# A change to a kernel

A Trainium2 kernel in raw Bass. Each change is traced through the code before it is run; then its result is given, and at the end why.

## The inputs

From the reference program:

~~~python
kernel_name = 'mk_xattn_ffn_d1_seqx_r4_45d182'
~~~

The reference program's inputs, by name, type and shape:

~~~text
x: float32 [32, 128, 256]
ctx_2048: float32 [32, 128, 512]
mask_BxS2_fk1: float32 [32, 128]
L0_xattn_W_src: float32 [512, 512]
L0_xattn_b_src: float32 [512]
L0_xattn_W_tgt: float32 [256, 256]
L0_xattn_b_tgt: float32 [256]
L0_xattn_W_out: float32 [256, 512]
L0_xattn_b_out: float32 [256]
L0_ffn_w1_w: float32 [1024, 256]
L0_ffn_w1_s: float32 [1024]
L0_ffn_w2_w: float32 [1024, 256]
L0_ffn_w2_s: float32 [1024]
L0_ffn_h1_w: float32 [1024, 1024]
L0_ffn_h1_s: float32 [1024]
L0_ffn_h2_w: float32 [1024, 1024]
L0_ffn_h2_s: float32 [1024]
L0_ffn_w3_w: float32 [256, 1024]
L0_ffn_w3_s: float32 [256]
~~~

## The kernel

This version passes the check below. Parts that the changes do not touch are left out, as marked.

~~~python
import numpy as np
import concourse.bass as bass
from concourse import mybir
from contextlib import ExitStack
F32, F32R, I32 = mybir.dt.float32, mybir.dt.float32r, mybir.dt.int32
U16, BF16 = mybir.dt.uint16, mybir.dt.bfloat16
ALU, ACT, AX = mybir.AluOpType, mybir.ActivationFunctionType, mybir.AxisListType
P = 128
B, D, DC, HID = 32, 256, 512, 1024
HEADS, DH = 8, 32
NB = 2
T = NB * P
TILES = B // NB
KD, KC, KH = D // P, DC // P, HID // P
ROWS = P // DH
SCALE = 1.0 / float(np.sqrt(DH))
EPS = 1e-5
CH = 1024
CHUNKS = 2 * KD + 2 * KH + KH * D // CH
EARLY = 2 * KD
WARM = 10
PAD = 8
MASKED = -3.0e38
PER = dict(
# ... lines 25 to 33 left out
def program(nc, x, ctxT, mask_row, mask_col, wsT, wvT, wtT, woT, b_cols, b_v, b_out, w1T, w2T, h1T, h2T,
            w3T, s_cols, s3, out):
    st = ExitStack()
    with st:
        def sb(name, shape, dt=F32):
            return st.enter_context(nc.sbuf_tensor(name, shape, dt))
        def with_raw(name, k, m):
            at_byte = -(-nc.sbuf_base // 32) * 32
            rounded = sb(name, [P, k, m], F32R)
            return rounded, nc.alloc_sbuf_tensor_at(name + "_raw", [P, k, m], F32, offset=at_byte)
# ... lines 44 to 48 left out
        WK, WV = sb("WK", [P, KC, D]), sb("WV", [P, KC, D])
        WQ, WO = sb("WQ", [P, KD, D]), sb("WO", [P, 2 * KD, D])
# ... lines 51 to 67 left out
        vb, v = sb("vb", [P, NB, D]), sb("v", [P, NB, D])
# ... lines 69 to 72 left out
        p_dram = [nc.dram_tensor(f"p_dram{j}", (ROWS, P, HEADS * DH), F32, kind="Internal").ap() for j in range(NB)]
# ... lines 74 to 77 left out
        x2h, x2l = sb("x2h", [P, KD, T], F32R), sb("x2l", [P, KD, T], F32R)
        hAh, hAl = sb("hAh", [P, KH, T], F32R), sb("hAl", [P, KH, T], F32R)
        hBh, tile1_home = with_raw("hBh", KH, T)
        hBl, mrow_home = with_raw("hBl", KH, T)
        g, sil = sb("g", [P, 2, 2, T]), sb("sil", [P, 4, T])
        y = sb("y", [P, NB, D])
# ... lines 84 to 86 left out
        def cT_of(a):
            return cT_1 if isinstance(a, int) and a == 1 else cT[:]
        def x_of(a):
            return x_in_1 if isinstance(a, int) and a == 1 else x_in[:]
        def mrow_of(a):
            return mrow_1 if isinstance(a, int) and a == 1 else mrow[:]
        F = [st.enter_context(nc.psum_tensor(f"F{i}", [P, 2, T], F32)) for i in range(2)]
        G = [st.enter_context(nc.psum_tensor(f"G{i}", [P, 2 * T], F32)) for i in range(2)]
        S = st.enter_context(nc.psum_tensor("S", [P, ROWS, NB, KD, P], F32))
        def s_bank(r):
            return S[:, r].rearrange("p j c s -> p (j c s)")
        def f_bank(i):
            return F[i][:].rearrange("p h t -> p (h t)")
        p_banks = [[s_bank(0), s_bank(1)], [f_bank(0), f_bank(1)]]
        tail_banks = [s_bank(2), s_bank(3)]
        o_banks = [G[0][:], s_bank(0)]
        def xt_bank(a):
            return f_bank(0) if isinstance(a, int) and a == 1 else G[0][:]
        def q_bank(a):
            return f_bank(1) if isinstance(a, int) and a == 1 else G[0][:]
        def v_bank(a):
            return f_bank(0) if isinstance(a, int) and a == 0 else G[1][:]
        def gate_banks(q):
            if q % 2:
                return F[0][:], F[1][:]
            return G[0][:].rearrange("p (h t) -> p h t", h=2), G[1][:].rearrange("p (h t) -> p h t", h=2)
        def sem(name):
            return st.enter_context(nc.semaphore(name))
        x_loaded = sem("x_loaded")
        x_loaded_1 = sem("x_loaded_1")
        ctx_loaded = sem("ctx_loaded")
# ... lines 118 to 135 left out
        qT_ready = sem("qT_ready")
        vb_ready = sem("vb_ready")
        v_ready = sem("v_ready")
        scores_done = sem("scores_done")
# ... lines 140 to 165 left out
        g_ready = sem("g_ready")
# ... lines 167 to 181 left out
        bv_loaded = sem("bv_loaded")
# ... lines 183 to 194 left out
        flag_ready = sem("flag_ready")
        stats_seen = sem("stats_seen")
        def at(name, tile, k):
            value = tile * PER[name] + k
            return max(value, 0) if isinstance(value, int) else value
        big = ((w1T, W1_raw, W1), (w2T, W2_raw, W2), (h1T, H1_raw, H1), (h2T, H2_raw, H2), (w3T, W3_raw, W3))
        chunks = [(src[:, k:k + CH // W.shape[2], :], raw[:, k:k + CH // W.shape[2], :], W[:, k:k + CH // W.shape[2], :])
                  for src, raw, W in big for k in range(0, W.shape[1], CH // W.shape[2])]
        assert len(chunks) == CHUNKS
        on_act = [0, 1, 2, 3, 4, 5, 10, 11, 12, 13, 14, 15, 16, 17, 20, 21]
        on_dve = [6, 7, 18, 19]
        on_pool = [8, 9]
        def wait_x(engine, a):
            if isinstance(a, int) and a == 1:
                engine.wait_ge(x_loaded_1, 16)
            else:
                engine.wait_ge(x_loaded, 16 if isinstance(a, int) and a == 0 else at("x_loaded", a - 1, 16))
        def wait_ctx(engine, a):
            if isinstance(a, int) and a == 1:
                engine.wait_ge(ctx_loaded_1, 16)
            else:
                engine.wait_ge(ctx_loaded, 16 if isinstance(a, int) and a == 0 else at("ctx_loaded", a - 1, 16))
        def wait_mrow(engine, a):
            if isinstance(a, int) and a == 1:
                engine.wait_ge(mrow_loaded_1, 16)
            else:
                engine.wait_ge(mrow_loaded, 16 if isinstance(a, int) and a == 0 else at("mrow_loaded", a - 1, 16))
        def low_halves(n):
            return chunks[n][1].bitcast(U16).rearrange("p k (m two) -> p (k m) two", two=2)[:, :, 0]
        block = st.enter_context(nc.Block())
        @block.sync
        def _(sp):
            def load_ctx(m):
                sp.wait_ge(v_done, at("v_done", m - 1, 1))
                sp.dma_start(cT[:], ctxT[bass.ds(m, 1)].rearrange("o p n -> (o p) n")).then_inc(ctx_loaded, 16)
            def load_mask_row(m):
                last = 0 if isinstance(m, int) and m == 2 else m - 1
                sp.wait_ge(kT_ready, at("kT_ready", last, 2))
                sp.wait_ge(qT_ready, at("qT_ready", last, 2))
                sp.wait_ge(mask_bias_ready, at("mask_bias_ready", last, 1))
                sp.dma_start(mrow[:], mask_row[bass.ds(m, 1)].broadcast_to([P, T])).then_inc(mrow_loaded, 16)
            def load_mask_col(m):
                sp.wait_ge(v_ready, at("v_ready", m - 1, 2))
                sp.dma_start(mcol[:], mask_col[bass.ds(m, 1)].rearrange("o p n -> (o p) n")).then_inc(mcol_loaded, 16)
            def load_x(m):
                last = 0 if isinstance(m, int) and m == 2 else m - 1
                sp.wait_ge(xn_ready, at("xn_ready", last, 2))
                sp.wait_ge(xb_ready, at("xb_ready", last, 2))
                sp.dma_start(x_in[:], x[bass.ds(m, 1)].rearrange("o p n -> (o p) n")).then_inc(x_loaded, 16)
            def turn_p(a, j):
                sp.wait_ge(pb_ready, at("pb_ready", a - 1, j + 1))
                sp.dma_start(p_dram[j].rearrange("s p n -> p s n"), pb[j][:]).then_inc(p_written[j], 16)
                sp.wait_ge(p_written[j], at("p_written", a - 1, 16))
                for s in range(ROWS):
                    sp.dma_start(pr[j][s * DH:(s + 1) * DH].rearrange("p r c s -> p (r c s)").rearrange("p (t n) -> p t n", t=ROWS),
                                 p_dram[j][s].rearrange("(t a) n -> a t n", a=DH)).then_inc(p_loaded[j], 16)
            def store(f):
                for j in range(NB):
                    sp.wait_ge(y_ready, at("y_ready", f, j + 1))
                    sp.dma_start(out[bass.ds(f * NB + j, 1)].rearrange("o p n -> (o p) n"),
                                 y[:, j, :]).then_inc(stored[j], 16)
            def tile(f, a, m):
                if m is not None:
                    load_ctx(m)
                    load_mask_row(m)
                if a is not None:
                    turn_p(a, 0)
                    turn_p(a, 1)
                if m is not None:
                    load_mask_col(m)
                    load_x(m)
                store(f)
            def load_chunks(ns):
                for n in ns:
                    src, raw, _ = chunks[n]
                    sp.dma_start(raw, src).then_inc(chunk_loaded[n], 16)
# ... lines 271 to 307 left out
            with sp.Else():
                sp.wait_ge(chunk_cast, EARLY + KH)
                sp.wait_ge(up_done, at("up_done", 0, 4))
                sp.wait_ge(raw_loaded, 32)
# ... lines 312 to 317 left out
            tile(0, 1, 3)
            with sp.Fori(1, TILES - 3) as i:
                tile(i, i + 1, i + 3)
            tile(TILES - 3, TILES - 2, None)
            tile(TILES - 2, TILES - 1, None)
            tile(TILES - 1, None, None)
            for j in range(NB):
                sp.wait_ge(stored[j], at("stored", TILES, 0))
        @block.tensor
        def _(pe):
            mm = nc.tensor.matmul
            def transposes_x(a):
                pe.wait_ge(xn_ready, at("xn_ready", a, 2))
                if isinstance(a, int) and a == 1:
                    pe.wait_ge(ptA_ready, 2)
                elif not isinstance(a, int) or a > 1:
                    pe.wait_ge(sil_ready, at("sil_ready", a - 2, KH - 2))
                for j in range(NB):
                    for c in range(KD):
                        ins = nc.tensor.transpose(xt_bank(a)[:, c * T + j * P:c * T + (j + 1) * P],
                                                  xn[:, j, c * P:(c + 1) * P], ident[:])
                ins.then_inc(xt_done, 1)
            def project_k(a, c):
                pe.wait_ge(wk_loaded, 16)
                wait_ctx(pe, a)
                if isinstance(a, int) and a == 1:
                    pe.wait_ge(kT_ready, at("kT_ready", 0, 2))
                elif not isinstance(a, int) or a > 1:
                    pe.wait_ge(g_ready, at("g_ready", a - 2, KH - 2))
                    if isinstance(a, int) and a == 2:
                        pe.wait_ge(vb_ready, at("vb_ready", 1, 1))
                for k in range(KC):
                    ins = mm(G[1][:, c * T:(c + 1) * T], WK[:, k, c * P:(c + 1) * P], cT_of(a)[:, k, :],
                             start=k == 0, stop=k == KC - 1)
                ins.then_inc(k_done, 1)
            def project_q(a):
                pe.wait_ge(xnT_ready, at("xnT_ready", a, 1))
                pe.wait_ge(wq_loaded, 16)
                if isinstance(a, int) and a == 1:
                    pe.wait_ge(ptV_ready, 2)
                for c in range(KD):
                    for k in range(KD):
                        ins = mm(q_bank(a)[:, c * T:(c + 1) * T], WQ[:, k, c * P:(c + 1) * P], xnT[:, k, :],
                                 start=k == 0, stop=k == KD - 1)
                ins.then_inc(q_done, 1)
            def project_v(a):
                pe.wait_ge(wv_loaded, 16)
                wait_ctx(pe, a)
                if not isinstance(a, int) or a > 0:
                    pe.wait_ge(kT_ready, at("kT_ready", a, 2))
                if isinstance(a, int) and a == 1:
                    pe.wait_ge(g_ready, at("g_ready", 0, KH - 2))
                for j in range(NB):
                    for k in range(KC):
                        ins = mm(v_bank(a)[:, j * D:(j + 1) * D], cT_of(a)[:, k, j * P:(j + 1) * P], WV[:, k, :],
                                 start=k == 0, stop=k == KC - 1)
                ins.then_inc(v_done, 1)
            def scores(a):
                pe.wait_ge(qT_ready, at("qT_ready", a, 2))
                pe.wait_ge(masked, at("masked", a - 1, 2))
                if isinstance(a, int) and a == 1:
                    pe.wait_ge(x2_ready, at("x2_ready", 0, 2))
                for c in range(KD):
                    pe.wait_ge(kT_ready, at("kT_ready", a, c + 1))
                    for j in range(NB):
                        for r in range(ROWS):
                            rows = slice(r * DH, (r + 1) * DH)
                            ins = mm(S[:, r, j, c, :], qT[rows, c, j * P:(j + 1) * P],
                                     kT[rows, c, j * P:(j + 1) * P], start=True, stop=True)
                ins.then_inc(scores_done, 1)
            def transpose_p_0(j):
                pe.wait_ge(probs_ready, at("probs_ready", 0, j + 1))
                if j == 0:
                    pe.wait_ge(masked, at("masked", 0, 2))
                else:
                    pe.wait_ge(v_ready, at("v_ready", 0, 2))
                for c in range(KD):
                    for r in range(ROWS):
                        ins = nc.tensor.transpose(p_banks[j][c][:, r * P:(r + 1) * P], pr[j][:, r, c, :], ident[:])
                    ins.then_inc(pt_done, 1)
            def attend_0(j):
                pe.wait_ge(v_ready, at("v_ready", 0, 2))
                pe.wait_ge(ptA_ready, j + 1)
                pe.wait_ge(ptV_ready, j + 1)
                for c in range(KD):
                    for r in range(ROWS):
                        h = c * ROWS + r
                        ins = mm(tail_banks[j][r * DH:(r + 1) * DH, c * P:(c + 1) * P], v[:, j, h * DH:(h + 1) * DH],
                                 pr[j][:, r, c, :], start=True, stop=True)
                ins.then_inc(av_done, 1)
            def out_proj_x_0(j):
                pe.wait_ge(xnO_ready, at("xnO_ready", 0, 1))
                pe.wait_ge(wo_loaded, 16)
                if j == 0:
                    pe.wait_ge(qT_ready, at("qT_ready", 0, 2))
                else:
                    pe.wait_ge(ptA_ready, 1)
                for k in range(KD):
                    mm(o_banks[j][:, 0:D], xnO[:, k, j * P:(j + 1) * P], WO[:, k, :], start=k == 0, stop=False)
            def out_proj_u_0(j):
                pe.wait_ge(upd_ready, at("upd_ready", 0, j + 1))
                for k in range(KD):
                    ins = mm(o_banks[j][:, 0:D], upd[:, j, k, :], WO[:, KD + k, :], start=False, stop=k == KD - 1)
                ins.then_inc(o_done, 1)
            def transpose_x2_0(j):
                pe.wait_ge(xn2_ready, at("xn2_ready", 0, j + 1))
                for c in range(KD):
                    ins = nc.tensor.transpose(tail_banks[j][:, c * P:(c + 1) * P], xn2[:, j, c * P:(c + 1) * P], ident[:])
                ins.then_inc(x2t_done, 1)
            def attend(a):
                pe.wait_ge(v_ready, at("v_ready", a, 2))
                if isinstance(a, int) and a == TILES - 1:
                    pe.wait_ge(sil_ready, at("sil_ready", a - 1, KH))
                else:
                    pe.wait_ge(qT_ready, at("qT_ready", a + 1, 2))
# ... lines 433 to 441 left out
            def out_proj(a):
                pe.wait_ge(xnO_ready, at("xnO_ready", a, 1))
                pe.wait_ge(wo_loaded, 16)
                if isinstance(a, int) and a == TILES - 1:
                    pe.wait_ge(g_ready, at("g_ready", a - 1, KH))
                else:
                    pe.wait_ge(vb_ready, at("vb_ready", a + 1, 1))
                for j in range(NB):
                    for k in range(2 * KD):
# ... lines 451 to 455 left out
            def transpose_x2(a):
                pe.wait_ge(xn2_ready, at("xn2_ready", a, 2))
                pe.wait_ge(upd_ready, at("upd_ready", a, 2))
                for j in range(NB):
                    for c in range(KD):
                        ins = nc.tensor.transpose(G[0][:, c * T + j * P:c * T + (j + 1) * P],
                                                  xn2[:, j, c * P:(c + 1) * P], ident[:])
                ins.then_inc(x2t_done, 2)
            def part_product(bank, W, k, cols, part, first, last, general):
                if general:
                    return mm(bank, W[1][:, k, cols], part[:, k, :].bitcast(F32), start=first, stop=last)
                return mm(bank, W[0][:, k, cols], part[:, k, :], start=first, stop=last)
            def ffn_group(bank, W, cols, hi, lo, general, ready=None):
                kk = W[0].shape[1]
                for k in range(kk):
                    if ready is not None:
                        ready(k)
                    part_product(bank, W, k, cols, hi, k == 0, False, general)
                    ins = part_product(bank, W, k, cols, lo, False, k == kk - 1, general)
                return ins
            def gate_up(f, q, general):
                gate_bank, up_bank = gate_banks(q)
                pe.wait_ge(x2_ready, at("x2_ready", f, 2))
                if q == 1 and isinstance(f, int) and f == 0:
                    pe.wait_ge(xnT_ready, at("xnT_ready", 1, 1))
                elif q == 1:
                    pe.wait_ge(scaled[0], at("scaled", f - 1, 1))
                elif q > 1:
                    pe.wait_ge(sil_ready, at("sil_ready", f, 2 * q - 2))
                for h in range(2):
                    cols = slice((2 * q + h) * P, (2 * q + h + 1) * P)
                    ins = ffn_group(gate_bank[:, h, :], (W1, W1_raw), cols, x2h, x2l, general)
                ins.then_inc(gate_done, 1)
                if q == 0 and isinstance(f, int) and f == 0:
                    pe.wait_ge(kT_ready, at("kT_ready", 1, 2))
                elif q == 1 and isinstance(f, int) and f == 0:
                    pe.wait_ge(qT_ready, at("qT_ready", 1, 2))
                elif q == 1:
                    pe.wait_ge(scaled[1], at("scaled", f - 1, 1))
                elif q > 1:
                    pe.wait_ge(g_ready, at("g_ready", f, 2 * q - 2))
                for h in range(2):
                    cols = slice((2 * q + h) * P, (2 * q + h + 1) * P)
                    ins = ffn_group(up_bank[:, h, :], (W2, W2_raw), cols, x2h, x2l, general)
                ins.then_inc(up_done, 1)
            def middle(f, q, half, general):
                W, hi, lo = ((H1, H1_raw), hAh, hAl) if q < 8 else ((H2, H2_raw), hBh, hBl)
                if half == 0 and q in (4, 8) and isinstance(f, int) and f == 0:
                    pe.wait_ge(chunk_cast, EARLY + (q // 4) * KH)
                    if q == 8 and general:
                        pe.wait_ge(raw_loaded, 112)
                if half == 0 and q == 4:
                    pe.wait_ge(sil_ready, at("sil_ready", f, KH))
                elif half == 0 and q == 5:
                    pe.wait_ge(g_ready, at("g_ready", f, KH))
                elif half == 0:
                    pe.wait_ge(gelu_ready, at("gelu_ready", f, 2 * (q - 5)))
                m = 2 * (q % 4) + half
                def ready(k):
                    if m == 0 and k % 2 == 0:
                        pe.wait_ge(h_ready, at("h_ready", f, q - 4 + k // 2 + 1))
                ins = ffn_group(F[q % 2][:, half, :], W, slice(m * P, (m + 1) * P), hi, lo, general, ready)
                if half:
                    ins.then_inc(mid_done, 1)
            def ffn_out(f, general):
                if isinstance(f, int) and f == 0:
                    pe.wait_ge(chunk_cast, CHUNKS)
                for j, ks in ((0, range(6)), (1, range(6)), (0, (6, 7)), (1, (6, 7))):
                    if ks[0] == 0:
                        pe.wait_ge(gelu_ready, at("gelu_ready", f, 14 + 2 * j))
                    for k in ks:
                        if j == 0 and k % 2 == 0:
                            pe.wait_ge(h_ready, at("h_ready", f, 8 + k // 2 + 1))
                        for q, h in enumerate((hAh, hAl)):
                            first, last = k == 0 and q == 0, k == KH - 1 and q == 1
                            lhsT = h[:, k, j * P:(j + 1) * P]
                            if general:
                                ins = mm(F[j][:, 0, :], lhsT.bitcast(F32), W3_raw[:, k, :], start=first, stop=last)
                            else:
                                ins = mm(F[j][:, 0, :], lhsT, W3[:, k, :], start=first, stop=last)
                    if ks[-1] == KH - 1:
                        ins.then_inc(out_done, 1)
            def gates_part(f, a, n, general):
                first = isinstance(f, int) and f == 0
                for q in range(4):
                    gate_up(f, q, general)
                    if first and q == 0:
                        scores(1)
                if first:
                    project_v(1)
                if n is not None:
                    transposes_x(n)
                    project_k(n, 0)
                    project_k(n, 1)
                    project_q(n)
                    project_v(n)
                    scores(n)
            def middle_part(f, a, general):
                for q in range(4, 12):
                    for half in range(2):
                        if a is not None and (q, half) == (8, 0):
                            attend(a)
                            out_proj(a)
                        if a is not None and (q, half) == (10, 0):
                            transpose_x2(a)
                        middle(f, q, half, general)
                ffn_out(f, general)
# ... lines 563 to 577 left out
            def tiles(general):
                middle_part(0, 1, general)
                with pe.Fori(1, TILES - 2) as i:
                    gates_part(i, i + 1, i + 2, general)
                    middle_part(i, i + 1, general)
                gates_part(TILES - 2, TILES - 1, None, general)
                middle_part(TILES - 2, TILES - 1, general)
                gates_part(TILES - 1, None, None, general)
                middle_part(TILES - 1, None, general)
# ... lines 587 to 614 left out
        def _(act):
            fn = nc.scalar.activation
            def silu(f, q):
                gate_bank, _ = gate_banks(q)
                for p in (2 * q, 2 * q + 1):
                    if not isinstance(f, int):
                        act.wait_ge(g_ready, at("g_ready", f, max(p - 3, 0)))
                    act.wait_ge(gate_done, at("gate_done", f, q + 1))
                    if isinstance(f, int) and (f or p > 3):
                        act.wait_ge(g_ready, at("g_ready", f, max(p - 3, 0)))
                    fn(sil[:, p % 4, :], gate_bank[:, p % 2, :], ACT.Silu, scale=scols[:, p:p + 1]).then_inc(sil_ready, 1)
            def gelu(f, q):
                act.wait_ge(h_ready, at("h_ready", f, q - 1))
                act.wait_ge(mid_done, at("mid_done", f, q - 3))
                for m in (0, 1):
                    col = KH + 2 * q + m
                    fn(g[:, q % 2, m, :], F[q % 2][:, m, :], ACT.Gelu,
                       scale=scols[:, col:col + 1]).then_inc(gelu_ready, 1)
            def copy_xnT(a):
                act.wait_ge(xt_done, at("xt_done", a, 1))
                act.wait_ge(q_done, at("q_done", a - 1, 1))
                act.wait_ge(xnO_ready, at("xnO_ready", a - 1, 1))
                fn(xnT[:].rearrange("p c t -> p (c t)"), xt_bank(a), ACT.Copy).then_inc(xnT_ready, 1)
            def keep_xnT(a):
                act.wait_ge(xnT_ready, at("xnT_ready", a, 1))
                act.wait_ge(o_done, at("o_done", a - 1, 2))
                fn(xnO[:], xnT[:], ACT.Copy).then_inc(xnO_ready, 1)
            def exps(a, j):
                act.wait_ge(negmax_ready, at("negmax_ready", a, j + 1))
                for r in range(ROWS):
                    for c in range(KD):
                        h = r * KD + c
                        ins = fn(pr[j][:, r, c, :], pr[j][:, r, c, :], ACT.Exp, bias=nmx[:, j, h:h + 1],
                                 scale=SCALE, accum_out=den[:, j, h:h + 1])
                ins.then_inc(exp_ready, 1)
            def scale_v(a):
                act.wait_ge(vb_ready, at("vb_ready", a, 1))
                act.wait_ge(mcol_loaded, at("mcol_loaded", a, 16))
                act.wait_ge(av_done, at("av_done", a - 1, 2))
                for j in range(NB):
                    fn(v[:, j, :], vb[:, j, :], ACT.Copy, scale=mcol[:, j:j + 1]).then_inc(v_ready, 1)
            def copy_pT_0(j):
                act.wait_ge(pt_done, 2 * j + 1)
                fn(pr[j][:, :, 0, :], p_banks[j][0].rearrange("p (r t) -> p r t", r=ROWS), ACT.Copy).then_inc(ptA_ready, 1)
            def copy_upd_0(j):
                act.wait_ge(av_done, at("av_done", 0, j + 1))
                fn(upd[:, j].rearrange("p c t -> p (c t)"), tail_banks[j][:, 0:KD * P], ACT.Copy).then_inc(upd_ready, 1)
            def x2_hi_0(j):
                act.wait_ge(x2t_done, at("x2t_done", 0, j + 1))
                fn(x2h[:, :, j * P:(j + 1) * P], tail_banks[j][:, 0:KD * P].rearrange("p (c t) -> p c t", c=KD),
                   ACT.Copy).then_inc(x2hi_ready, 1)
            def copy_upd(a):
                act.wait_ge(av_done, at("av_done", a, 2))
                act.wait_ge(o_done, at("o_done", a - 1, 2))
                fn(upd[:].rearrange("p j c t -> p (j c t)"), G[0][:], ACT.Copy).then_inc(upd_ready, 2)
            def x2_hi(a):
                act.wait_ge(x2t_done, at("x2t_done", a, 2))
                act.wait_ge(up_done, at("up_done", a - 1, 4))
                fn(x2h[:].rearrange("p c t -> p (c t)"), G[0][:], ACT.Copy).then_inc(x2hi_ready, 2)
            def look(ns):
                for n in ns:
                    act.wait_ge(chunk_loaded[n], 16)
                    looked = on_act.index(n)
                    act.wait_ge(act_looked, max(looked - 1, 0))
                    fn(look_out[:, looked % 2, :], low_halves(n), ACT.Copy,
                       accum_out=low_bits[:, n:n + 1]).then_inc(act_looked, 1)
            def tile(f, a, n):
                first = isinstance(f, int) and f == 0
                for q in range(4):
                    silu(f, q)
                    if first:
                        look((on_act[6:7], on_act[7:9], on_act[9:10], on_act[10:13])[q])
                if n is not None:
                    copy_xnT(n)
                if first:
                    look(on_act[13:16])
                if a is not None:
                    exps(a, 0)
                    exps(a, 1)
                if first:
                    scale_v(1)
                for q in range(4, 12):
                    gelu(f, q)
                    if a is not None and q == 7:
                        copy_upd(a)
                        if n is not None:
                            scale_v(n)
                    if n is not None and q == 8:
                        keep_xnT(n)
                    if a is not None and q == 9:
                        x2_hi(a)
            act.wait_ge(consts_ready, 2)
            fn(act_set[:], neg_half[:, 0:1], ACT.Exp).then_inc(act_set_ready, 1)
            copy_xnT(0)
            keep_xnT(0)
            look(on_act[:4])
            exps(0, 0)
            exps(0, 1)
            copy_pT_0(0)
            copy_upd_0(0)
            copy_pT_0(1)
            copy_upd_0(1)
            look(on_act[4:5])
            copy_xnT(1)
            keep_xnT(1)
            act.wait_ge(scales_loaded, 16)
            x2_hi_0(0)
            x2_hi_0(1)
            look(on_act[5:6])
            tile(0, 1, 2)
            with act.Fori(1, TILES - 2) as i:
# ... lines 726 to 729 left out
        def _(dve):
            V = nc.vector
            def keep_residual(f):
                dve.wait_ge(x1_ready, at("x1_ready", f, 2))
                dve.wait_ge(y_ready, at("y_ready", f - 1, 2))
                V.tensor_copy(res[:], x1[:]).then_inc(res_ready, 1)
            def ln1_stats(a):
                wait_x(dve, a)
                for j in range(NB):
                    V.bn_stats(st1[:, j, :], x_of(a)[:, j, :]).then_inc(stats1, 1)
                dve.wait_ge(stats1, at("stats1", a, 2))
                dve.sem_inc(stats_seen, 1)
                for j in range(NB):
                    V.bn_aggr(mv1[:, j, :], st1[:, j, :]).then_inc(stats1, 1)
                dve.wait_ge(stats1, at("stats1", a, 4))
                V.tensor_scalar_add(ve1[:], mv1[:, :, 1], EPS).then_inc(veps1, 1)
            def ln1_apply(a):
                dve.wait_ge(rstd1, at("rstd1", a, 1))
                dve.wait_ge(xt_done, at("xt_done", a - 1, 1))
                for j in range(NB):
                    V.tensor_scalar(xn[:, j, :], x_of(a)[:, j, :], mv1[:, j, 0:1], rs1[:, j:j + 1],
                                        ALU.subtract, ALU.mult).then_inc(xn_ready, 1)
            def mask_bias(a):
                wait_mrow(dve, a)
                V.tensor_scalar(mbias[:], mrow_of(a), 0.0, MASKED, ALU.is_equal, ALU.mult).then_inc(mask_bias_ready, 1)
            def bias_mask_k(a):
                wait_mrow(dve, a)
                dve.wait_ge(scores_done, at("scores_done", a - 1, 1))
                dve.wait_ge(k_done, at("k_done", a, 2))
                for c in range(KD):
                    V.scalar_tensor_tensor(kT[:, c, :], G[1][:, c * T:(c + 1) * T], bcols[:, c:c + 1],
                                           mrow_of(a), ALU.add, ALU.mult).then_inc(kT_ready, 1)
            def bias_mask_q(a):
                dve.wait_ge(q_done, at("q_done", a, 1))
                wait_mrow(dve, a)
                dve.wait_ge(scores_done, at("scores_done", a - 1, 1))
                for c in range(KD):
                    V.scalar_tensor_tensor(qT[:, c, :], q_bank(a)[:, c * T:(c + 1) * T], bcols[:, KD + c:KD + c + 1],
                                           mrow_of(a), ALU.add, ALU.mult).then_inc(qT_ready, 1)
            def bias_v(a):
                dve.wait_ge(v_done, at("v_done", a, 1))
                dve.wait_ge(v_ready, at("v_ready", a - 1, 2))
                dve.wait_ge(bv_loaded, 16)
                V.tensor_tensor(vb[:], G[1][:].rearrange("p (j n) -> p j n", j=NB),
                                    bv_bc[:].unsqueeze(1).broadcast_to([P, NB, D]), ALU.add).then_inc(vb_ready, 1)
            def bias_v_0():
                dve.wait_ge(v_done, at("v_done", 0, 1))
                dve.wait_ge(bv_masked, 1)
                dve.wait_ge(vb_ready, at("vb_ready", 0, 1))
                for j in range(NB):
                    V.scalar_tensor_tensor(v[:, j, :], v_bank(0)[:, j * D:(j + 1) * D], mcol[:, j:j + 1], vb[:, j, :],
                                           ALU.mult, ALU.add).then_inc(v_ready, 1)
            def mask_scores(a, j):
                dve.wait_ge(scores_done, at("scores_done", a, 1))
                dve.wait_ge(av_done, at("av_done", a - 1, 2))
                dve.wait_ge(mask_bias_ready, at("mask_bias_ready", a, 1))
                bias = mbias[:, j * P:(j + 1) * P].unsqueeze(1).unsqueeze(1).broadcast_to([P, ROWS, KD, P])
                V.tensor_tensor(pr[j][:], S[:, :, j, :, :], bias, ALU.add).then_inc(masked, 1)
            def row_max(a, j):
                dve.wait_ge(masked, at("masked", a, j + 1))
                V.tensor_reduce(mx[:, j, :], pr[j][:].rearrange("p r c s -> p (r c) s"),
                                AX.X, ALU.max).then_inc(max_ready, 1)
                dve.wait_ge(max_ready, at("max_ready", a, j + 1))
                dve.wait_ge(exp_ready, at("exp_ready", a - 1, j + 1))
                V.tensor_scalar_mul(nmx[:, j, :], mx[:, j, :], -SCALE).then_inc(negmax_ready, 1)
            def normalise(a, j):
                dve.wait_ge(exp_ready, at("exp_ready", a, j + 1))
                V.reciprocal(rden[:, j, :], den[:, j, :]).then_inc(recip, 1)
                dve.wait_ge(recip, at("recip", a, j + 1))
                p8 = pr[j][:].rearrange("p r c s -> p (r c) s")
                V.tensor_tensor(p8, p8, rden[:, j, :].unsqueeze(2).broadcast_to([P, HEADS, P]),
                                ALU.mult).then_inc(probs_ready, 1)
            def copy_pT_0(j):
                dve.wait_ge(pt_done, 2 * j + 2)
                V.tensor_copy(pr[j][:, :, 1, :], p_banks[j][1].rearrange("p (r t) -> p r t", r=ROWS)).then_inc(ptV_ready, 1)
            def turn_blocks(a, j):
                dve.wait_ge(probs_ready, at("probs_ready", a, j + 1))
                dve.wait_ge(p_written[j], at("p_written", a - 1, 0))
                V.transpose(pb[j][:].rearrange("p s (h b) -> p h s b", b=DH),
                            pr[j][:].rearrange("p r c (s b) -> p (r c) s b", b=DH)).then_inc(pb_ready, 1)
            def residual_ln2_stats_0(j):
                dve.wait_ge(o_done, at("o_done", 0, j + 1))
                dve.wait_ge(xb_ready, at("xb_ready", 0, 2))
                V.tensor_tensor(x1[:, j, :], o_banks[j][:, 0:D], xb[:, j, :], ALU.add).then_inc(x1_ready, 1)
                dve.wait_ge(x1_ready, at("x1_ready", 0, j + 1))
                V.bn_stats(st2[:, j, :], x1[:, j, :]).then_inc(stats2, 1)
                dve.wait_ge(stats2, at("stats2", 0, 2 * j + 1))
                dve.sem_inc(stats_seen, 1)
                V.bn_aggr(mv2[:, j, :], st2[:, j, :]).then_inc(stats2, 1)
                dve.wait_ge(stats2, at("stats2", 0, 2 * j + 2))
                V.tensor_scalar_add(ve2[:, j:j + 1], mv2[:, j, 1:2], EPS).then_inc(veps2, 1)
            def ln2_apply_0(j):
                dve.wait_ge(rstd2, at("rstd2", 0, j + 1))
                V.tensor_scalar(xn2[:, j, :], x1[:, j, :], mv2[:, j, 0:1], rs2[:, j:j + 1],
                                ALU.subtract, ALU.mult).then_inc(xn2_ready, 1)
            def x2_lo_0(j):
                dve.wait_ge(x2hi_ready, at("x2hi_ready", 0, j + 1))
                part = slice(j * P, (j + 1) * P)
                V.tensor_tensor(x2l[:, :, part], tail_banks[j][:, 0:KD * P].rearrange("p (c t) -> p c t", c=KD),
                                x2h[:, :, part].bitcast(F32), ALU.subtract).then_inc(x2_ready, 1)
# ... lines 830 to 842 left out
            def ln2_apply(a):
                dve.wait_ge(rstd2, at("rstd2", a, 2))
                dve.wait_ge(x2t_done, at("x2t_done", a - 1, 2))
                for j in range(NB):
                    V.tensor_scalar(xn2[:, j, :], x1[:, j, :], mv2[:, j, 0:1], rs2[:, j:j + 1],
                                        ALU.subtract, ALU.mult).then_inc(xn2_ready, 1)
            def x2_lo(a):
                dve.wait_ge(x2hi_ready, at("x2hi_ready", a, 2))
                dve.wait_ge(up_done, at("up_done", a - 1, 4))
                V.tensor_tensor(x2l[:].rearrange("p c t -> p (c t)"), G[0][:],
                                x2h[:].rearrange("p c t -> p (c t)").bitcast(F32), ALU.subtract).then_inc(x2_ready, 2)
            def gate_times_up(f, q):
                _, up_bank = gate_banks(q)
                dve.wait_ge(up_done, at("up_done", f, q + 1))
                dve.wait_ge(h_ready, at("h_ready", f, max(q - 1, 0)))
                for p in (2 * q, 2 * q + 1):
                    dve.wait_ge(sil_ready, at("sil_ready", f, p + 1))
                    V.scalar_tensor_tensor(g[:, q % 2, p % 2, :], up_bank[:, p % 2, :], scols[:, KH + p:KH + p + 1],
                                               sil[:, p % 4, :], ALU.mult, ALU.mult).then_inc(g_ready, 1)
            def split(f, q):
                hi, lo = ((hAh, hAl), (hBh, hBl), (hAh, hAl))[q // 4]
                pair = slice(2 * (q % 4), 2 * (q % 4) + 2)
                if q < 4:
                    dve.wait_ge(g_ready, at("g_ready", f, 2 * q + 2))
                    dve.wait_ge(out_done, at("out_done", f - 1, 2))
                elif q < 8:
                    dve.wait_ge(gelu_ready, at("gelu_ready", f, 2 * (q - 4) + 2))
                    dve.wait_ge(mid_done, at("mid_done", f - 1, 8))
                    if q == 4 and isinstance(f, int) and f == 0:
                        dve.wait_ge(xb_ready, at("xb_ready", 1, 2))
                else:
                    dve.wait_ge(gelu_ready, at("gelu_ready", f, 2 * (q - 4) + 2))
                    dve.wait_ge(mid_done, at("mid_done", f, 4))
                V.tensor_copy(hi[:, pair, :], g[:, q % 2, :, :]).then_inc(hi_ready, 1)
                dve.wait_ge(hi_ready, at("hi_ready", f, q + 1))
                V.tensor_tensor(lo[:, pair, :], g[:, q % 2, :, :], hi[:, pair, :].bitcast(F32),
                                ALU.subtract).then_inc(h_ready, 1)
            def scale_out(f, j):
                dve.wait_ge(out_done, at("out_done", f, j + 1))
                if j == 0 and isinstance(f, int) and f == 0:
                    dve.wait_ge(s3_loaded, 16)
                dve.wait_ge(stored[j], at("stored", f - 1, 16))
                V.tensor_tensor(y[:, j, :], F[j][:, 0, :], s3_bc[:], ALU.mult).then_inc(scaled[j], 1)
            def add_residual(f, j):
                dve.wait_ge(scaled[j], at("scaled", f, 1))
                V.tensor_tensor(y[:, j, :], y[:, j, :], res[:, j, :], ALU.add).then_inc(y_ready, 1)
            def look(n):
                dve.wait_ge(chunk_loaded[n], 16)
                V.tensor_reduce(low_bits[:, n:n + 1], low_halves(n), AX.X, ALU.max).then_inc(dve_looked, 1)
            def count_low_bits(i, last):
                dve.wait_ge(act_looked, sum(n < last for n in on_act))
                dve.wait_ge(dve_looked, sum(n < last for n in on_dve))
                dve.wait_ge(pool_looked, sum(n < last for n in on_pool))
                V.tensor_reduce(low_most[:, i:i + 1], low_bits[:, 0:last], AX.X, ALU.max).then_inc(counted, 1)
            def raise_flag(i):
                dve.wait_ge(low_summed, i + 1)
                V.tensor_scalar(flag[:, i:i + 1], most[:, i:i + 1], 0.0, 1.0, ALU.is_equal, ALU.mult).then_inc(flag_ready, 1)
            def tile(f, a, n, m):
                first = isinstance(f, int) and f == 0
                keep_residual(f)
                gate_times_up(f, 0)
                if first:
                    mask_scores(1, 0)
                split(f, 0)
                if first:
                    ln1_stats(2)
                gate_times_up(f, 1)
                split(f, 1)
                gate_times_up(f, 2)
                if first:
                    row_max(1, 0)
                    ln1_apply(2)
                gate_times_up(f, 3)
                split(f, 2)
                split(f, 3)
                if first:
                    bias_v(1)
                if first:
                    mask_scores(1, 1)
                    row_max(1, 1)
                    for c in on_dve[2:]:
                        look(c)
                if n is not None:
                    bias_mask_k(n)
                if first:
                    count_low_bits(1, CHUNKS)
                if n is not None:
                    mask_bias(n)
                    bias_mask_q(n)
                if first:
                    raise_flag(1)
                if a is not None:
                    normalise(a, 0)
                if n is not None:
                    bias_v(n)
                if a is not None:
                    turn_blocks(a, 0)
                    normalise(a, 1)
                    turn_blocks(a, 1)
                for q in range(4, 8):
                    split(f, q)
                if n is not None:
                    mask_scores(n, 0)
                    row_max(n, 0)
                if a is not None:
                    residual_ln2_stats(a)
                    ln2_apply(a)
                split(f, 8)
                split(f, 9)
                if a is not None:
                    x2_lo(a)
                if n is not None:
                    mask_scores(n, 1)
                split(f, 10)
                if m is not None:
                    ln1_stats(m)
                    ln1_apply(m)
                split(f, 11)
                if n is not None:
                    row_max(n, 1)
                scale_out(f, 0)
                scale_out(f, 1)
                add_residual(f, 0)
                add_residual(f, 1)
            ln1_stats(0)
            ln1_apply(0)
            mask_bias(0)
            dve.wait_ge(bias_loaded, 16)
            bias_mask_q(0)
            bias_mask_k(0)
            mask_scores(0, 0)
            row_max(0, 0)
            count_low_bits(0, EARLY)
            mask_scores(0, 1)
            raise_flag(0)
            row_max(0, 1)
            normalise(0, 0)
            bias_v_0()
# ... lines 981 to 983 left out
            copy_pT_0(1)
            ln1_apply(1)
            residual_ln2_stats_0(0)
            residual_ln2_stats_0(1)
            ln2_apply_0(0)
            ln2_apply_0(1)
            x2_lo_0(0)
            x2_lo_0(1)
            bias_mask_k(1)
            look(on_dve[0])
            bias_mask_q(1)
            mask_bias(1)
            look(on_dve[1])
            dve.wait_ge(scales_loaded, 16)
            tile(0, 1, 2, 3)
            with dve.Fori(1, TILES - 3) as i:
                tile(i, i + 1, i + 2, i + 3)
            tile(TILES - 3, TILES - 2, TILES - 1, None)
            tile(TILES - 2, TILES - 1, None, None)
            tile(TILES - 1, None, None, None)
        @block.gpsimd
        def _(pool):
            Gp = nc.gpsimd
            def inverse_std1(a):
                pool.wait_ge(veps1, at("veps1", a, 1))
                Gp.tensor_tensor(rs1[:], ve1[:], neg_half[:], ALU.pow).then_inc(rstd1, 1)
            def add_bias(a):
                wait_x(pool, a)
                pool.wait_ge(x1_ready, at("x1_ready", a - 1, 2))
                pool.wait_ge(bo_loaded, 16)
                for j in range(NB):
                    Gp.tensor_tensor(xb[:, j, :], x_of(a)[:, j, :], bo_bc[:], ALU.add).then_inc(xb_ready, 1)
            def inverse_std2(a):
                pool.wait_ge(veps2, at("veps2", a, 2))
                Gp.tensor_tensor(rs2[:], ve2[:], neg_half[:], ALU.pow).then_inc(rstd2, 2)
            def inverse_std2_0(j):
                pool.wait_ge(veps2, at("veps2", 0, j + 1))
                Gp.tensor_tensor(rs2[:, j:j + 1], ve2[:, j:j + 1], neg_half[:, 0:1], ALU.pow).then_inc(rstd2, 1)
            def sum_low_bits(i):
                pool.wait_ge(counted, i + 1)
                Gp.tensor_reduce(most[:, i:i + 1], low_most[:, i:i + 1], AX.C, ALU.max).then_inc(low_summed, 1)
            def mask_bv():
                pool.wait_ge(bv_loaded, 16)
                pool.wait_ge(mcol_loaded, 16)
                Gp.tensor_scalar(vb[:, 0, :], bv_bc[:], mcol[:, 0:1], None, ALU.mult).then_inc(bv_masked, 1)
                Gp.tensor_scalar(vb[:, 1, :], bv_bc[:], mcol[:, 1:2], None, ALU.mult).then_inc(vb_ready, 1)
            def look(n):
                pool.wait_ge(chunk_loaded[n], 16)
                Gp.tensor_reduce(low_bits[0:1, n:n + 1], low_halves(n), AX.XYZWC, ALU.max).then_inc(pool_looked, 1)
            def cast(n):
                _, raw, W = chunks[n]
                for ns, looked in ((on_act, act_looked), (on_dve, dve_looked), (on_pool, pool_looked)):
                    if n in ns:
                        pool.wait_ge(looked, ns.index(n) + 1)
                Gp.tensor_copy(W, raw).then_inc(chunk_cast, 1)
            def tile(a, n, m):
                inverse_std2(a)
                if n is not None:
                    add_bias(n)
                if m is not None:
                    inverse_std1(m)
# ... lines 1045 to 1076 left out
            for n in range(EARLY + KH, CHUNKS - 2):
                if n % 2 == 0:
                    pool.wait_ge(h_ready, at("h_ready", 0, 5 + (n - EARLY - KH) // 2))
                cast(n)
            for n in range(CHUNKS - 2, CHUNKS):
# ... lines 1082 to 1087 left out
def kernel(x, ctx_2048, mask_BxS2_fk1, L0_xattn_W_src, L0_xattn_b_src, L0_xattn_W_tgt, L0_xattn_b_tgt,
# ... lines 1089 to 1092 left out
    A = np.asarray
    def by_chunk(w):
        w = A(w).T
        return w.reshape(w.shape[0] // P, P, w.shape[1]).transpose(1, 0, 2)
    def columns(*vs):
        return np.concatenate([A(v).reshape(-1, P).T for v in vs], axis=1)
# ... lines 1099 to 1113 left out
    ins = [nc.dram_tensor(n, a.shape, mybir.dt.from_np(a.dtype), kind="ExternalInput").ap() for n, a in arrays.items()]
    out = nc.dram_tensor("out", (B, P, D), F32, kind="ExternalOutput").ap()
# ... lines 1116 to 1119 left out
~~~

## The check

Each version is built for the chip and then run in the instruction-level simulator with its race detector on. The run must end, and the outputs must be finite and agree with the reference within bounds. A version can fail by a data race, a semaphore race, a deadlock, NaN or inf, wrong values, a read of memory that it has not written, or a refusal by the build. The simulator fills memory that was never written with NaN and refuses most reads of bytes that still belong to an earlier tile.

## Change 1, to the kernel above

~~~diff
--- before.py
+++ after.py
@@ -105,7 +105,7 @@
         def q_bank(a):
             return f_bank(1) if isinstance(a, int) and a == 1 else G[0][:]
         def v_bank(a):
-            return f_bank(0) if isinstance(a, int) and a == 0 else G[1][:]
+            return f_bank(a) if isinstance(a, int) and a < 2 else G[1][:]
         def gate_banks(q):
             if q % 2:
                 return F[0][:], F[1][:]
@@ -201,8 +201,8 @@
         chunks = [(src[:, k:k + CH // W.shape[2], :], raw[:, k:k + CH // W.shape[2], :], W[:, k:k + CH // W.shape[2], :])
                   for src, raw, W in big for k in range(0, W.shape[1], CH // W.shape[2])]
         assert len(chunks) == CHUNKS
-        on_act = [0, 1, 2, 3, 4, 5, 10, 11, 12, 13, 14, 15, 16, 17, 20, 21]
-        on_dve = [6, 7, 18, 19]
+        on_act = [0, 1, 2, 3, 4, 5, 7, 10, 11, 12, 13, 14, 15, 16, 20, 21]
+        on_dve = [6, 17, 18, 19]
         on_pool = [8, 9]
         def wait_x(engine, a):
             if isinstance(a, int) and a == 1:
@@ -344,8 +344,6 @@
                     pe.wait_ge(kT_ready, at("kT_ready", 0, 2))
                 elif not isinstance(a, int) or a > 1:
                     pe.wait_ge(g_ready, at("g_ready", a - 2, KH - 2))
-                    if isinstance(a, int) and a == 2:
-                        pe.wait_ge(vb_ready, at("vb_ready", 1, 1))
                 for k in range(KC):
                     ins = mm(G[1][:, c * T:(c + 1) * T], WK[:, k, c * P:(c + 1) * P], cT_of(a)[:, k, :],
                              start=k == 0, stop=k == KC - 1)
@@ -366,7 +364,7 @@
                 if not isinstance(a, int) or a > 0:
                     pe.wait_ge(kT_ready, at("kT_ready", a, 2))
                 if isinstance(a, int) and a == 1:
-                    pe.wait_ge(g_ready, at("g_ready", 0, KH - 2))
+                    pe.wait_ge(g_ready, at("g_ready", 0, KH))
                 for j in range(NB):
                     for k in range(KC):
                         ins = mm(v_bank(a)[:, j * D:(j + 1) * D], cT_of(a)[:, k, j * P:(j + 1) * P], WV[:, k, :],
@@ -508,6 +506,8 @@
                     pe.wait_ge(sil_ready, at("sil_ready", f, KH))
                 elif half == 0 and q == 5:
                     pe.wait_ge(g_ready, at("g_ready", f, KH))
+                    if isinstance(f, int) and f == 0:
+                        pe.wait_ge(vb_ready, at("vb_ready", 1, 1))
                 elif half == 0:
                     pe.wait_ge(gelu_ready, at("gelu_ready", f, 2 * (q - 5)))
                 m = 2 * (q % 4) + half
@@ -541,12 +541,14 @@
                     gate_up(f, q, general)
                     if first and q == 0:
                         scores(1)
-                if first:
-                    project_v(1)
                 if n is not None:
-                    transposes_x(n)
+                    if not first:
+                        transposes_x(n)
                     project_k(n, 0)
                     project_k(n, 1)
+                    if first:
+                        transposes_x(2)
+                        project_v(1)
                     project_q(n)
                     project_v(n)
                     scores(n)
@@ -680,19 +682,21 @@
                        accum_out=low_bits[:, n:n + 1]).then_inc(act_looked, 1)
             def tile(f, a, n):
                 first = isinstance(f, int) and f == 0
+                early = isinstance(f, int) and f == TILES - 2
+                if early:
+                    exps(a, 0)
                 for q in range(4):
                     silu(f, q)
                     if first:
-                        look((on_act[6:7], on_act[7:9], on_act[9:10], on_act[10:13])[q])
+                        look((on_act[6:7], on_act[7:9], on_act[9:11], on_act[11:16])[q])
                 if n is not None:
                     copy_xnT(n)
-                if first:
-                    look(on_act[13:16])
                 if a is not None:
-                    exps(a, 0)
+                    if not early:
+                        exps(a, 0)
+                    if first:
+                        scale_v(1)
                     exps(a, 1)
-                if first:
-                    scale_v(1)
                 for q in range(4, 12):
                     gelu(f, q)
                     if a is not None and q == 7:
@@ -901,29 +905,33 @@
                 first = isinstance(f, int) and f == 0
                 keep_residual(f)
                 gate_times_up(f, 0)
+                split(f, 0)
                 if first:
                     mask_scores(1, 0)
-                split(f, 0)
+                gate_times_up(f, 1)
+                split(f, 1)
                 if first:
                     ln1_stats(2)
-                gate_times_up(f, 1)
-                split(f, 1)
                 gate_times_up(f, 2)
                 if first:
                     row_max(1, 0)
                     ln1_apply(2)
-                gate_times_up(f, 3)
-                split(f, 2)
+                if n is not None:
+                    gate_times_up(f, 3)
+                    split(f, 2)
+                else:
+                    split(f, 2)
+                    gate_times_up(f, 3)
                 split(f, 3)
                 if first:
-                    bias_v(1)
-                if first:
                     mask_scores(1, 1)
-                    row_max(1, 1)
-                    for c in on_dve[2:]:
-                        look(c)
                 if n is not None:
                     bias_mask_k(n)
+                if first:
+                    row_max(1, 1)
+                    bias_v(1)
+                    for c in on_dve[1:]:
+                        look(c)
                 if first:
                     count_low_bits(1, CHUNKS)
                 if n is not None:
@@ -933,10 +941,13 @@
                     raise_flag(1)
                 if a is not None:
                     normalise(a, 0)
-                if n is not None:
+                if n is not None and not first:
                     bias_v(n)
                 if a is not None:
                     turn_blocks(a, 0)
+                if first:
+                    bias_v(2)
+                if a is not None:
                     normalise(a, 1)
                     turn_blocks(a, 1)
                 for q in range(4, 8):
@@ -961,8 +972,11 @@
                 if n is not None:
                     row_max(n, 1)
                 scale_out(f, 0)
+                if a is None:
+                    add_residual(f, 0)
                 scale_out(f, 1)
-                add_residual(f, 0)
+                if a is not None:
+                    add_residual(f, 0)
                 add_residual(f, 1)
             ln1_stats(0)
             ln1_apply(0)
@@ -990,10 +1004,9 @@
             x2_lo_0(0)
             x2_lo_0(1)
             bias_mask_k(1)
+            mask_bias(1)
+            bias_mask_q(1)
             look(on_dve[0])
-            bias_mask_q(1)
-            mask_bias(1)
-            look(on_dve[1])
             dve.wait_ge(scales_loaded, 16)
             tile(0, 1, 2, 3)
             with dve.Fori(1, TILES - 3) as i:
~~~

### Trace

1. The diff, in order.
- `v_bank`: tile 1 moves from `G[1]` to `f_bank(1)`, which is `F[1]`.
- `on_act`/`on_dve`: chunks 7 and 17 swap engines.
- `project_k`: the wait on `vb_ready` for a == 2 is removed.
- `project_v`: for a == 1 the `g_ready` wait becomes KH.
- `middle`: at q == 5, f == 0, a `vb_ready` wait is added.
- `gates_part`, first tile: `project_k(2, ·)`, `transposes_x(2)`, `project_v(1)`, then `project_q(2)`.
- ACT `tile`: an early `exps(a, 0)` at f == TILES-2, regrouped looks, and `scale_v(1)` between the two exps.
- DVE `tile`: `split`, `mask_scores`, `ln1_stats`, `bias_mask_k`, `row_max`, `bias_v`, looks and `add_residual` are reordered.
- DVE prologue: `mask_bias(1)`, `bias_mask_q(1)`, and one look.

2. Looks. `CHUNKS` = 4 + 16 + 2 = 22. The lists hold 16 + 4 + 2 = 22 distinct numbers. ACT takes [:4], [4:5], [5:6] in the prologue and [6:7], [7:9], [9:11], [11:16] in the tile, which is all 16 in order. DVE takes [0] and [1:]. `cast(n)` uses `ns.index(n) + 1`, and both lists remain ascending, so counts match. `count_low_bits(0, EARLY)` asks for four ACT looks (0 to 3), unchanged. The loads behind chunks 17 to 21 are left out, so nothing is concluded about when they start.

3. New bank for V(1). Its last users are `gate_up(0, 3)` with up bank `F[1]`, read by `gate_times_up(0, 3)`, which takes `g_ready` to 8. `project_v(1)` now waits for KH = 8, which closes that. Q(1) in `F[1]` was read before it, and gate_up(0, 1) already waited `qT_ready`. The next writer is `middle(0, 5)` into `F[1]`, guarded by the new `vb_ready` wait for tile 1. The producer's side is consistent.

4. The consumer's side. Which bank does `bias_v(1)` read? Its body, untouched by the diff, is `V.tensor_tensor(vb[:], G[1][:].rearrange("p (j n) -> p j n", j=NB), ...)`. Only `bias_v_0` goes through `v_bank(0)`. So V(1) lands in `F[1]`, while `bias_v(1)` reads `G[1]`. No printed line reads V(1) out of `F[1]`.

5. What does `G[1]` hold then? PE order in the first tile is `project_k(2, 0)`, `project_k(2, 1)` into `G[1]`, transposes into `G[0]`, `project_v(1)` into `F[1]` with `v_done` = 2, `project_q(2)` into `G[0]`, `project_v(2)` into `G[1]`. `bias_v(1)` waits `v_done` >= 2, so `G[1]` holds K(2) at the earliest. Values for tile 1 would be wrong whichever way the timing falls.

6. Is that read ordered against `project_v(2)`, which rewrites `G[1]`? Its waits are `wv_loaded`, the context, and `kT_ready` >= at(2, 2) = 6. DVE now runs `bias_mask_k(2)`, then `row_max(1, 1)`, then `bias_v(1)`, so `kT_ready` reaches 6 before the read is issued. Before it PE waits for `xn_ready` at tile 2 and `xnT_ready` at tile 2. The first comes from `ln1_apply(2)`, earlier on DVE. The second comes from ACT's `copy_xnT(2)`, which waits `xt_done`, `q_done` of tile 1 and `xnO_ready` of tile 1. None depends on `bias_v(1)`. The removed line in `project_k` was the wait that held `G[1]`, and its replacement sits in `middle(0, 5)`, after `project_v(2)`. So nothing orders the DVE read of `G[1]` before the PE write. The Trainium skill's PSUM page says TensorE and VectorE on the same bank and quadrant at once is a collision raised as an error, with no arbitration. This is an open race as well as a wrong source.

7. Does anything hang first? `project_k(2)` now stands before `project_v(1)` and waits for the context of tile 2. `load_ctx(m)` waits for `v_done` at m-1, which for m = 2 would be 2, met only by `project_v(1)`: a cycle if that helper loads tile 2. The load for tile 2 lies in omitted lines 271 to 317; `load_x` and `load_mask_row` special-case m == 2 and `load_ctx` does not, so it may be a separate load waiting only for tile 0. This stays undecided and is not guessed at. `ln1_apply(2)` and `g_ready` 6 and 8 all precede `bias_v(1)` on DVE, so no printed cycle exists there.

8. cT_1. If it overlays `hBh`, `split(0, 4)` overwrites it after `gelu_ready` 2, hence after the first `mid_done`, hence after `project_v(1)` in PE order, where matmuls complete in program order. Closed.

9. Early exps. For f = TILES-2, a = TILES-1, the wait is `negmax_ready`, raised by `row_max(n, 0)` in DVE tile TILES-3, with scores of that tile issued in PE's gates part of TILES-3. `den` of the previous tile was read by `normalise` before that `row_max` on DVE. No wait on a later silu exists. Sound.

10. DVE tail. With n None, `split(f, 2)` waits `g_ready` 6, already produced, and `gate_times_up(f, 3)` writes `g[:, 1]` after `h_ready` >= 2. `scale_out(f, 1)` and `add_residual(f, 0)` touch different halves of `y`, with `scaled[0]` waited for. `bias_v(2)` after `turn_blocks(1, 0)` waits `v_ready` of tile 1, supplied by ACT's `scale_v(1)`, which now stands before `exps(1, 1)` and needs `vb_ready` 2 from the earlier `bias_v(1)`. No cycle. `scale_v(1)` waits `av_done` of tile 0, already met.

11. Prologue. `mask_bias(1)` moves ahead of `bias_mask_q(1)`. The only earlier readers of `mbias` are the tile 0 `mask_scores` calls on the same engine, and DVE has waited for `masked` 2 in `row_max(0, 1)` before `mask_bias(1)`. Closed.

12. Weighing. The decisive fault is `bias_v(1)` still reading `G[1]` while V(1) sits in `F[1]`. It gives wrong values, but the same read is unordered against `project_v(2)` writing that bank, and a race detector should meet this before outputs are compared. A deadlock through the unseen load of context 2 is the second possibility. The forecast is a data race on `G[1]` in the first tile.

Verdict before the run: it fails with a data race (chance of passing: 3 in 100).

### Result

The version failed with a data race.

~~~text
PsumBankConflict: PSUM bank conflict (core 0): DVE READ(G1) and the earlier PE WRITE(G1) both use PSUM bank 3, partitions 0-31, and nothing orders them: the earlier instruction is PE instruction #220 and engine DVE is only synchronized with PE instructions through #210.
Prior Instruction I-609 :  PE Matmult out=[dt.float32@G1_set+256:[[512, 128], [1, 256]]] in=[dt.float32@WV_set+256:[[1024, 128], [1, 256]], dt.float32@cT_set+384:[[1024, 128], [1, 128]]] start_tensor_calc=False stop_tensor_calc=False tile_size=(128, 128) tile_position=(0, 0) 
Current Instruction I-6782 : DVE TensorTensor wait:S[bv_loaded]>=16 out=[dt.float32@vb_set:[[512, 128], [1, 512]]] in=[dt.float32@G1_set:[[512, 128], [1, 512]], dt.float32@bv_bc_set:[[256, 128], [0, 2], [1, 256]]] op=AluOpType.add  update:S[vb_ready]++1
~~~

## Trying a fix

Step 4 of the trace found the source and step 6 the missing order: DVE I-6782 is `bias_v(1)` reading G1, PE #220 (I-609) is `project_v(2)` writing it, and DVE is synchronized only through #210. `bias_v` has to read the bank that `v_bank(a)` names.

~~~diff
--- before.py
+++ after.py
@@ -775,5 +775,5 @@
                 dve.wait_ge(v_ready, at("v_ready", a - 1, 2))
                 dve.wait_ge(bv_loaded, 16)
-                V.tensor_tensor(vb[:], G[1][:].rearrange("p (j n) -> p j n", j=NB),
+                V.tensor_tensor(vb[:], v_bank(a).rearrange("p (j n) -> p j n", j=NB),
                                     bv_bc[:].unsqueeze(1).broadcast_to([P, NB, D]), ALU.add).then_inc(vb_ready, 1)
             def bias_v_0():
~~~

`bias_v(1)` now reads `F[1]` after `v_done` reaches 2. The next writer, `middle(0, 5)`, waits for `vb_ready` 2. Later tiles keep `G[1]`, and `project_v(2)` has only `bias_mask_k(2)` to wait for there. PE had already reached #220, so step 7's feared cycle over the context of tile 2 did not stop it. What remains is a left-out load or cast that depends on the moved looks, which weighs little. Chance of passing: 88 in 100.

The patched version passed the check.

The pass bears the cause out: the one line that differs moves the read of `bias_v(1)` from `G[1]` to `F[1]`, and the race is gone. It does not show how a chip behaves, since the patched version was not run on one. The patch cures the fault: it adds no wait, gives up no part of the change, and leaves every later `bias_v` call on `G[1]`. `bias_v_0` already reads through `v_bank(0)`, so no other printed reader of V needs mending.

## Why change 1 failed

The rule is that the reader of a PSUM result must name the bank that its writer used, and that the next write by another engine to the same bank and quadrant as a read must be ordered after the read. The first half follows from the data flow in the code, the second from the conflict message and the PSUM page of the Trainium skill. Before the change, V(1) lay in `G[1]` for writer and reader alike, and `vb_ready` 2 held `project_k(2, 0)` back. A chip would be harmed too: `G[1]` never holds V(1) at that read, and an overlapping access collides.

The trace in hindsight. The forecast was right, by the real cause. Steps 4 to 6 decided it and hold, as do their counts: `kT_ready` 6 and `v_done` 2. Step 7 left the load of context 2 open; the pass of the patched version settles in the simulator that no deadlock arises there. Step 8 is conditional on where `cT_1` lies, which is not printed. The wrong values named in steps 5 and 12 have the same source line and are absent from the patched version; no run shows those values.

To carry over. When a change moves a result to another PSUM bank, check that every reader names the bank that the writer now uses. Where it also drops the wait that held the old bank, check which later matmul may now rewrite that bank while something still reads it.
